# A change to a kernel

A Trainium2 kernel in raw Bass. Each change is traced through the code before it is run; then its result is given, and at the end why.

## The inputs

From the reference program:

~~~python
kernel_name = 'mk_dlrm_tower_d1_rec_r8_a99a77'
~~~

The reference program's inputs, by name, type and shape:

~~~text
dense_ctx: float32 [2048, 16]
ids: int32 [2048, 32]
tbl_0: float32 [125000, 64]
tbl_1: float32 [1000, 64]
tbl_2: float32 [1000, 64]
tbl_3: float32 [1000, 64]
tbl_4: float32 [12500, 64]
tbl_5: float32 [1250, 64]
tbl_6: float32 [12500, 64]
tbl_7: float32 [1250, 64]
tbl_8: float32 [1250, 64]
tbl_9: float32 [1000, 64]
tbl_10: float32 [1000, 64]
tbl_11: float32 [125000, 64]
tbl_12: float32 [12500, 64]
tbl_13: float32 [125000, 64]
tbl_14: float32 [12500, 64]
tbl_15: float32 [1000, 64]
tbl_16: float32 [1000, 64]
tbl_17: float32 [12500, 64]
tbl_18: float32 [12500, 64]
tbl_19: float32 [12500, 64]
tbl_20: float32 [1250, 64]
tbl_21: float32 [12500, 64]
tbl_22: float32 [1000, 64]
tbl_23: float32 [1000, 64]
tbl_24: float32 [1250, 64]
tbl_25: float32 [1000, 64]
tbl_26: float32 [1000, 64]
tbl_27: float32 [1000, 64]
tbl_28: float32 [1250, 64]
tbl_29: float32 [1250, 64]
tbl_30: float32 [1250, 64]
tbl_31: float32 [1000, 64]
W_top1: float32 [512, 512]
b_top1: float32 [512]
W_top2: float32 [512, 256]
b_top2: float32 [256]
W_top3: float32 [256, 1]
L0_rec_w: float32 [496, 64, 64]
~~~

## The kernel

This version passes the check below. Lines that stand in the diff are not repeated here, as marked.

~~~python
from contextlib import ExitStack
import concourse.bass as bass
from concourse import mybir
BATCH, FIELDS, EMBED, CTX = 2048, 32, 64, 16
HID1, HID2 = 512, 256
P = 128
TILE = 512
# ... lines 8 to 113 stand in the diff
    with ExitStack() as stack:
        def sb(name, shape, dt=F32):
            return stack.enter_context(nc.sbuf_tensor(name, shape, dt))
        def sem(name):
            return stack.enter_context(nc.semaphore(name))
        const_sb = sb("const_sb", [P, const.shape[1]])
        ident = const_sb[:, 0:P]
        sel_duo = const_sb[:, P:P + 62]
# ... lines 122 to 132 stand in the diff
        w1_sb = sb("w1_sb", [P, KTILES, HID1])
        w2_sb = sb("w2_sb", [P, HID1 // P, HID2])
        w3_sb = sb("w3_sb", [P, HID2 // P])
        b1_sb = sb("b1_sb", [P, HID1 // P])
        b2_sb = sb("b2_sb", [P, HID2 // P])
        main_ps = stack.enter_context(nc.psum_tensor("main_ps", [P, 2 * MAIN, TILE], F32))
        z_ps = stack.enter_context(nc.psum_tensor("z_ps", [P, TILE], F32))
        x_ps = stack.enter_context(nc.psum_tensor("x_ps", [P, TILE], F32))
        const_in = sem("const_in")
# ... lines 142 to 180 stand in the diff
                pool.indirect_dma_start(
                    out=emb[:, n % G_SLOTS, s, odd * EMBED:(odd + 1) * EMBED], out_offset=None,
# ... lines 183 to 223 stand in the diff
            for dst, src in ((w1_sb, w1), (w2_sb, w2)):
                sp.dma_start(dst[:, :, :], src).then_inc(mlp_in, 16)
# ... lines 226 to 326 stand in the diff
                    reduce_round(t, n)
                elif kind == "mlp":
# ... lines 329 to 394 stand in the diff
                    mlp(t, n)
def kernel(**inputs):
    import numpy as np
    import concourse.bacc as bacc
# ... lines 399 to 432 stand in the diff
        "b2": a["b_top2"].reshape(HID2 // P, P).T,
        "ctx": a["dense_ctx"].T,
    }
    for f in range(FIELDS):
        arrays[f"tbl_{f}"] = a[f"tbl_{f}"]
    arrays = {f"in_{k}": np.ascontiguousarray(v) for k, v in arrays.items()}
# ... lines 439 to 445 stand in the diff
~~~

## The check

Each version is built for the chip and then run in the instruction-level simulator with its race detector on. The run must end, and the outputs must be finite and agree with the reference within bounds. A version can fail by a data race, a semaphore race, a deadlock, NaN or inf, wrong values, a read of memory that it has not written, or a refusal by the build. The simulator fills memory that was never written with NaN and refuses most reads of bytes that still belong to an earlier tile. The race detector takes semaphore waits and drains, with what follows from them, as order. Queue order serves between TensorE's matmuls and transposes, except in the row-tile case below; on another engine it does not order a compute instruction's write after an earlier compute instruction's read, whatever the distance. It also counts as data races, when nothing orders them, two engines on one PSUM bank and 32-partition quadrant, reads included; two matmuls from different row tiles of one tiling mode into one bank and quadrant; and two Pool instructions in which different Q7 cores both read or both write the same 16 partitions, the cores being counted from each operand's start partition. A wait on an engine's compute instruction covers its earlier compute instructions. Most reads of SBUF or PSUM bytes last written under another tensor's name are refused, padding included.

## Change 1, to the kernel above

~~~diff
--- before.py
+++ after.py
@@ -8,106 +8,164 @@
 TILES = BATCH // TILE
 SUBS = TILE // P
 DUOS, QUADS = FIELDS // 2, FIELDS // 4
-HALF, BLOCK = EMBED // 2, 32
+PART, BLOCK = EMBED // 2, 32
 PAIRS = FIELDS * (FIELDS - 1) // 2
 KTILES = 4
 MLP_STEPS = HID1 // P + HID2 // P + 1
-GATHERS = 16 * 2 * SUBS
-def ahead(n):
-    return 2 if n < 10 else 3 if n < DUOS else G_SLOTS
 def pair_index(i, j):
+    i, j = min(i, j), max(i, j)
     return i * (FIELDS - 1) - i * (i - 1) // 2 + j - i - 1
-def order_pieces():
-    pieces = []
-    for m in range(DUOS - 1, 1, -1):
-        if m % 2 == 0:
-            pieces.append(("duo", m, m + 1))
-        pieces += [("low", m, q) for q in range(QUADS - 1, m // 2, -1)]
-    pieces.insert(len(pieces) - 2, ("duo", 0, 1))
-    return pieces + [("low", m, q) for q in range(QUADS - 1, 0, -1) for m in (1, 0)]
-SECOND = {"duo": "twin", "low": "high"}
-PIECES = order_pieces()
-ROUND = 4
-ROUNDS = 2 * len(PIECES) // ROUND
-UNITS = []
-for _r in range(ROUNDS):
-    _two = PIECES[2 * _r:2 * _r + 2]
-    UNITS += _two + [(SECOND[_k], _a, _b) for _k, _a, _b in _two]
+def order_groups():
+    low = []
+    for m in range(13, 1, -1):
+        low += [(m, q) for q in range(QUADS - 1, m // 2, -1)]
+    low += [(m, q) for q in range(QUADS - 1, 0, -1) for m in (1, 0)]
+    groups = [("low", low[k:k + 2]) for k in range(0, len(low), 2)]
+    for at, q in ((2, 7), (7, 5), (18, 3), (29, 1)):
+        groups.insert(at, ("star", (q, q - 1)))
+    return groups
+GROUPS = order_groups()
+NGROUP = len(GROUPS)
+SLOTS4 = 4
+def star_units(qa, qb):
+    a, b = [4 * qa + k for k in range(4)], [4 * qb + k for k in range(4)]
+    return [((a[2], (a[0], a[1])), (a[1], (a[0], a[3]))),
+            ((b[0], (b[2], b[3])), (b[1], (b[0], b[3]))),
+            ((b[2], (b[1], b[3])), (a[3], (a[0], a[2])))]
+UNITS = [(g, p) for g in range(NGROUP) for p in range(4 if GROUPS[g][0] == "low" else 3)]
 NUNIT = len(UNITS)
-def duos_of(u):
-    kind, m, q = UNITS[u]
-    return (m, q) if kind in ("duo", "twin") else (m, 2 * q, 2 * q + 1)
-def moved_of(u):
-    kind, m, q = UNITS[u]
-    return (m, q) if kind in ("duo", "twin") else (m,)
-FIRST_OF_DUO = [min(u for u in range(NUNIT) if m in duos_of(u)) for m in range(DUOS)]
-FINAL_OF_DUO = [max(u for u in range(NUNIT) if m in moved_of(u)) for m in range(DUOS)]
-FIRST_OF_QUAD = [min((u for u, (k, _, q) in enumerate(UNITS) if k == "low" and q == Q), default=-1) for Q in range(QUADS)]
-FINAL_OF_QUAD = [max((u for u, (k, _, q) in enumerate(UNITS) if k == "high" and q == Q), default=-1) for Q in range(QUADS)]
-ROUNDS_KT = ROUNDS // KTILES
+FIRST = [min((u for u, (g, _) in enumerate(UNITS) if g == k), default=NUNIT) for k in range(NGROUP + 1)]
+ROUNDS = [(t, g) for t in range(TILES) for g in range(NGROUP)]
+def unit0(G):
+    t, g = divmod(G, NGROUP)
+    return NUNIT * t + FIRST[g]
+def sources(u):
+    g, p = UNITS[u]
+    kind, what = GROUPS[g]
+    if kind == "low":
+        return (what[p % 2][0],)
+    return tuple(side[0] // 2 for side in star_units(*what)[p])
+def duos_needed(u):
+    g, p = UNITS[u]
+    kind, what = GROUPS[g]
+    if kind == "low":
+        m, q = what[p % 2]
+        return (m, 2 * q, 2 * q + 1)
+    return tuple({f // 2 for s, fs in star_units(*what)[p] for f in (s, *fs)})
+def quad_of(u):
+    g, p = UNITS[u]
+    return GROUPS[g][1][p % 2][1] if GROUPS[g][0] == "low" else None
+ALL_UNITS = range(NUNIT)
+FIRST_DUO = [min(u for u in ALL_UNITS if m in duos_needed(u)) for m in range(DUOS)]
+FIRST_SOURCE = [min(u for u in ALL_UNITS if m in sources(u)) for m in range(DUOS)]
+FINAL_DUO = [max(u for u in ALL_UNITS if m in (sources(u) if GROUPS[UNITS[u][0]][0] == "low" else duos_needed(u))) for m in range(DUOS)]
+FIRST_QUAD = [min((u for u in ALL_UNITS if quad_of(u) == q), default=-1) for q in range(QUADS)]
+FINAL_QUAD = [max((u for u in ALL_UNITS if quad_of(u) == q), default=-1) for q in range(QUADS)]
+STARS = [g for g in range(NGROUP) if GROUPS[g][0] == "star"]
+STAR_GROUP = {GROUPS[g][1][0]: g for g in STARS}
+FINAL_STAR = {q: FIRST[g] + 2 for q, g in STAR_GROUP.items()}
+ROUNDS_KT = NGROUP // KTILES
 W_SLOTS, W_PART = 64, 8
 W_PARTS = W_SLOTS // W_PART
+PARTS_TILE = NGROUP * SLOTS4 // W_PART
 MAIN = 3
-P_SLOTS = 16
+P_ROUNDS = 4
 PAST = 3
-LAG = 4
-E_SLOTS = 8
+E_SLOTS, MIX_SLOTS = 8, 4
 Q_SLOTS = 8
 G_SLOTS = 6
-FULL = [r for r in range(ROUNDS) if all(PIECES[2 * r + h][0] == "low" for h in range(2))]
-FOLDS = [(t, r) for t in range(TILES) for r in FULL if (t == TILES - 1 or r not in (9, 17, 25, 29)) and (t < TILES - 1 or r < ROUNDS - 3)]
-POOL_GATHERS = 4
-def z_row(u, x, n):
-    r, p = divmod(u, ROUND)
-    kt, rr = divmod(r, ROUNDS_KT)
-    return kt * P + 32 * (2 * (p % 2) + x) + 4 * rr + n + (2 if UNITS[u][0] == "twin" else 0)
+COMPARED = (13, 12, 11)
+CHUNK = 125
+TABLE_ROWS = {26: 1000, 27: 1000, 24: 1250, 25: 1000, 22: 1000, 23: 1000}
+OH_PAIRS = 4
+CHUNKS = {f: n // CHUNK for f, n in TABLE_ROWS.items()}
+COMPARED_FIELDS = [2 * m + x for m in COMPARED for x in range(2)]
+MOST_CHUNKS = max(CHUNKS.values())
+IOTA = {}
+for _n in sorted(set(CHUNKS.values())):
+    IOTA[_n] = sum(IOTA_N for IOTA_N in IOTA)
+OH_STEPS = [(m, k, [x for x in range(2) if k < CHUNKS[2 * m + x]]) for m in COMPARED
+            for k in range(max(CHUNKS[2 * m], CHUNKS[2 * m + 1]))]
+OH_MADE = [sum(len(OH_STEPS[j][2]) for j in range(i + 1)) for i in range(len(OH_STEPS))]
+ARRIVE = (13, 15, 12, 14, 11, *range(10, -1, -1))
+def foldable(g):
+    return GROUPS[g][0] == "low"
+MLP_AT = (6, 10, 14, 18, 22, 26, 30)
+V_FOLDS = [(t, g - 1) for t in range(1, TILES) for g in MLP_AT if foldable(g - 1)]
+UNFOLDED = {0: range(32), 1: (3, 11, 19, 27), 2: (3, 11, 19, 27), 3: (3, 11, 19, 27, 30, 31)}
+FOLDS = [(t, g) for t, g in ROUNDS if foldable(g) and g not in UNFOLDED[t] and (t, g) not in V_FOLDS]
+def z_row(rr, p, x, n, star):
+    return 32 * (2 * (p % 2) + x) + 4 * rr + n + (2 if star and p >= 2 else 0)
 def w1_rows():
-    rows, ctx = [0] * (KTILES * P), 0
-    for u, (kind, m, q) in enumerate(UNITS):
-        for x in range(2):
-            for n in range(4 if kind in ("low", "high") else 2):
-                if kind == "twin" and n == x:
-                    rows[z_row(u, x, n)] = PAIRS + ctx
+    rows = [0] * (KTILES * P)
+    ctx = 0
+    for g, (kind, what) in enumerate(GROUPS):
+        kt, rr = divmod(g, ROUNDS_KT)
+        if kind == "low":
+            for p, (m, q) in enumerate(what):
+                for x in range(2):
+                    for n in range(4):
+                        rows[kt * P + z_row(rr, p, x, n, False)] = pair_index(2 * m + x, 4 * q + n)
+        else:
+            for p, unit in enumerate(star_units(*what)):
+                for x, (s, fs) in enumerate(unit):
+                    for n, f in enumerate(fs):
+                        rows[kt * P + z_row(rr, p, x, n, True)] = pair_index(s, f)
+            for x in range(2):
+                for n in range(2):
+                    rows[kt * P + z_row(rr, 3, x, n, True)] = PAIRS + ctx
                     ctx += 1
-                elif kind == "twin":
-                    k = q if x == 0 else m
-                    rows[z_row(u, x, n)] = pair_index(2 * k, 2 * k + 1)
-                else:
-                    rows[z_row(u, x, n)] = pair_index(2 * m + x, 2 * q + n if kind == "duo" else 4 * q + n)
     return rows
-W1_ROWS = w1_rows()
-CTX_ROWS = [[(z % P, W1_ROWS[z] - PAIRS) for z in range(kt * P, kt * P + P) if W1_ROWS[z] >= PAIRS] for kt in range(KTILES)]
-DUO_ROUNDS = (-9, -7, -5, -3, -1, 1, 3, 5, 7, 9, 11, 13, 15, 17, 19, 21)
-MLP_ROUNDS = (6, 10, 14, 18, 22, 26, 30)
+DUO_AT = (-9, -7, -5, -3, -1, 1, 3, 5, 7, 9, 11, 13, 15, 17, 19, 21)
 def order_events():
     due = {}
+    def put(n, event):
+        due.setdefault(n, []).append(event)
     for t in range(TILES):
-        for j, r in enumerate(DUO_ROUNDS):
-            m = DUOS - 1 - j
-            at = t * NUNIT + ROUND * r if t else min(FIRST_OF_DUO[m] - (j > 6), ROUND * (r + 1) if j > 12 else NUNIT)
-            due.setdefault(at, []).append(("duo", t, m))
+        at, last = {}, 0
+        for m in ARRIVE if t == 0 else range(DUOS - 1, -1, -1):
+            j = DUOS - 1 - m
+            if t == 0:
+                n = max(min(FIRST_DUO[m] - 1, unit0(DUO_AT[j] + 1) if j > 12 else NUNIT), 0)
+            else:
+                n = min(unit0(NGROUP * t + DUO_AT[j]), NUNIT * t + FIRST_DUO[m])
+            at[m] = last = max(n, last)
+            put(at[m], ("duo", t, m))
+        for q in range(QUADS - 1, -1, -1):
+            g = STAR_GROUP[q if q % 2 else q + 1]
+            put(max(unit0(max(NGROUP * t + g - 2 - q % 2, 0)), at[2 * q], at[2 * q + 1]), ("mix", t, q))
         if t:
-            for n, r in enumerate(MLP_ROUNDS):
-                due.setdefault(t * NUNIT + ROUND * r, []).append(("mlp", t - 1, n))
+            for n, g in enumerate(MLP_AT):
+                put(unit0(NGROUP * t + g), ("mlp", t - 1, n))
     ev = []
-    for t in range(TILES):
-        for u in range(NUNIT):
-            ev += due.get(t * NUNIT + u, [])
+    for G, (t, g) in enumerate(ROUNDS):
+        for u in range(FIRST[g], FIRST[g + 1]):
+            ev += due.get(NUNIT * t + u, [])
             ev.append(("unit", t, u))
-            if u % ROUND == LAG - 1:
-                r = t * ROUNDS + u // ROUND - PAST
-                if r >= 0:
-                    ev.append(("reduce", r // ROUNDS, r % ROUNDS))
-                    if r % ROUNDS_KT == ROUNDS_KT - 1:
-                        ev.append(("z", r // ROUNDS, r % ROUNDS // ROUNDS_KT))
-    ev += [("reduce", TILES - 1, ROUNDS - k) for k in range(PAST, 0, -1)] + [("z", TILES - 1, KTILES - 1)]
+        ev.append(("end", t, g))
+        if G >= PAST:
+            pt, pg = ROUNDS[G - PAST]
+            ev.append(("reduce", pt, pg))
+            if pg % ROUNDS_KT == ROUNDS_KT - 1:
+                ev.append(("z", pt, pg // ROUNDS_KT))
+    ev += [("reduce", *ROUNDS[-k]) for k in range(PAST, 0, -1)] + [("z", TILES - 1, KTILES - 1)]
     return ev + [("mlp", TILES - 1, n) for n in range(MLP_STEPS)]
 EVENTS = order_events()
-EVICTED = {}
+EVICTED, MIXED, TRANSPOSED, KEPT = {}, {}, {}, {}
 for _e in EVENTS:
     if _e[0] in ("duo", "mlp"):
         EVICTED[_e] = len(EVICTED) + 1
-def dlrm_tower(nc, const, ids, wsrc, w1, w2, w3, b1, b2, ctx_t, tables, out):
+    if _e[0] == "duo":
+        TRANSPOSED[_e[1:]] = len(TRANSPOSED) + 1
+        if _e[2] > 1:
+            KEPT[_e[1:]] = len(KEPT) + 1
+    elif _e[0] == "mix":
+        MIXED[_e] = len(MIXED) + 1
+GATHERED_DUOS = [_e[1:] for _e in EVENTS if _e[0] == "duo" and (_e[1] or _e[2] not in COMPARED)]
+RING = {duo: n for n, duo in enumerate(GATHERED_DUOS)}
+DUO_GATHERS = 2 * SUBS
+FREE_ROUNDS, POOL_GATHERS = 20, 4
+def dlrm_tower(nc, const, ids, ids_c, wsrc, w1, w2, w3, b1, b2, ctx_t, tables, out):
     F32, I32 = mybir.dt.float32, mybir.dt.int32
     ALU, ACT = mybir.AluOpType, mybir.ActivationFunctionType
     LOW, UP = slice(0, EMBED), slice(EMBED, P)
@@ -122,11 +180,10 @@
         sel_quad = const_sb[:, P + 62:P + 122]
         idx = sb("idx", [P, TILES, FIELDS * SUBS], I32)
         emb = sb("emb", [P, G_SLOTS, SUBS, P])
-        e_t = sb("e_t", [P, E_SLOTS, TILE])
+        e_t = sb("e_t", [P, E_SLOTS + MIX_SLOTS, TILE])
         quad_t = sb("quad_t", [P, Q_SLOTS, 2, TILE])
         w_sb = sb("w_sb", [P, W_SLOTS, P])
-        prod = sb("prod", [P, 2 * P_SLOTS, TILE])
-        y_sb = sb("y_sb", [1, TILE])
+        prod = sb("prod", [P, 8 * P_ROUNDS, TILE])
         z_sb = sb("z_sb", [P, 2, KTILES, TILE])
         h1 = sb("h1", [P, HID1 // P, TILE])
         h2 = sb("h2", [P, HID2 // P, TILE])
@@ -142,39 +199,66 @@
         mlp_in = sem("mlp_in")
         ctx_in = sem("ctx_in")
         idx_in = [sem("idx_first"), sem("idx_rest")]
+        compare_in = [sem(f"compare_in{m}") for m in COMPARED]
         w_in = [sem(f"w_in{k}") for k in range(W_PARTS)]
         gathered = [sem(f"gathered{s}") for s in range(G_SLOTS)]
+        hot_made = sem("hot_made")
+        hot_used = sem("hot_used")
         transposed = sem("transposed")
         kept = sem("kept")
         evicted = sem("evicted")
+        mixed = sem("mixed")
         mains = sem("mains")
         products = sem("products")
         dma_folded = [sem(f"dma_folded{k}") for k in range(4)]
+        v_folded = sem("v_folded")
         reduced = sem("reduced")
         z_out = sem("z_out")
         mlp_ps = sem("mlp_ps")
         y_out = sem("y_out")
         block = stack.enter_context(nc.Block())
-        def duo_number(t, m):
-            return DUOS * t + DUOS - 1 - m
-        def e_duo(t, m, n=1):
-            s = duo_number(t, m) % E_SLOTS
-            return e_t[:, s:s + n, :]
+        def e_slot(m):
+            return (DUOS - 1 - m) % E_SLOTS
+        def e_duo(m):
+            return e_t[:, e_slot(m), :]
+        def two_of_e(first, second):
+            flat = e_t[:, :, :].rearrange("p s n -> p (s n)")
+            return bass.AP(e_t, TILE * first, [list(flat.ap[0]), [TILE * (second - first), 2], [1, TILE]])
+        def star_operand(qa, qb, p):
+            if p == 0:
+                return two_of_e(e_slot(2 * qa), E_SLOTS)
+            if p == 1:
+                return two_of_e(e_slot(2 * qb + 1), E_SLOTS + 1)
+            return two_of_e(E_SLOTS + 2, E_SLOTS + 3)
         def quad_slot(t, q):
             return ((QUADS - 1) * t + QUADS - 1 - q) % Q_SLOTS
         def mlp_bank(t, n):
             return main_ps[:, n, :] if t == TILES - 1 and n < 2 * MAIN else x_ps[:, :]
+        def prod_tile(G, p, x):
+            return 8 * (G % P_ROUNDS) + 2 * p + x
+        z_flat = z_sb[:, :, :, :].rearrange("p a k n -> p (a k n)")
+        h1_flat, h2_flat = h1[:, :, :].rearrange("p k n -> p (k n)"), h2[:, :, :].rearrange("p k n -> p (k n)")
+        homes = {26: (h1_flat, 0), 27: (h1_flat, 512), 25: (h1_flat, 1024), 22: (h1_flat, 1536), 23: (h2_flat, 0),
+                 24: (z_flat, TILE * len(COMPARED_FIELDS))}
+        def table(f):
+            home, at = homes[f]
+            return home[0:CHUNK, at:at + EMBED * CHUNKS[f]]
+        def compared_ids(f):
+            i = COMPARED_FIELDS.index(f)
+            return z_flat[:, TILE * i:TILE * i + TILE].bitcast(I32)
+        def hot(i, x):
+            return prod[0:CHUNK, 8 * (P_ROUNDS - 1) + 2 * (i % OH_PAIRS) + x, :]
         @block.gpsimd
         def _(pool):
             pool.wait_ge(idx_in[0], 16)
             pool.nop(nofuse=True)
             def gather(n, k):
-                t, m = n // DUOS, DUOS - 1 - n % DUOS
-                if n == DUOS and k == 0:
+                t, m = GATHERED_DUOS[n]
+                if k == 0 and t and GATHERED_DUOS[n - 1][0] == 0:
                     pool.wait_ge(idx_in[1], 16)
                     pool.nop(nofuse=True)
-                if n >= ahead(n) and k == 0:
-                    pool.wait_ge(transposed, n - ahead(n) + 1)
+                if k == 0 and n >= G_SLOTS:
+                    pool.wait_ge(transposed, TRANSPOSED[GATHERED_DUOS[n - G_SLOTS]])
                     pool.nop(nofuse=True)
                 odd, s = divmod(k, SUBS)
                 f = 2 * m + odd
@@ -183,41 +267,49 @@
                     in_=tables[f], in_offset=bass.IndirectOffsetOnAxis(
                         ap=idx[:, t, f * SUBS + s:f * SUBS + s + 1], axis=0),
                 ).then_inc(gathered[n % G_SLOTS], 16)
-            def fold(t, r):
-                n = FOLDS.index((t, r))
-                s = 2 * ((NUNIT * t + ROUND * r) % P_SLOTS)
-                pool.wait_ge(products, NUNIT * t + ROUND * (r + 1))
+            def fold(t, g):
+                n = FOLDS.index((t, g))
+                s = prod_tile(NGROUP * t + g, 0, 0)
+                pool.wait_ge(products, unit0(NGROUP * t + g + 1))
                 pool.nop(nofuse=True)
                 pool.dma_start(prod[:, s:s + 4, :].rearrange("p a n -> p (a n)"), prod[:, s + 4:s + 8, :].rearrange("p a n -> p (a n)"),
                                accum_op=ALU.add).then_inc(dma_folded[n % 4], 16)
-            todo = [(n, k) for n in range(TILES * DUOS) for k in range(2 * SUBS)]
+            todo = [(n, k) for n in range(len(GATHERED_DUOS)) for k in range(DUO_GATHERS)]
             seen = 0
             for kind, t, n in EVENTS:
-                if kind == "duo":
-                    seen = duo_number(t, n) + 1
-                elif kind == "unit" and n % ROUND == ROUND - 1:
-                    paced = t > 0 or n > 10 * ROUND
-                    room = len([g for g in todo if g[0] < seen + ahead(g[0])])
-                    for _ in range(min(room, POOL_GATHERS) if paced else room):
+                if kind == "duo" and (t, n) in RING:
+                    while todo and todo[0][0] <= RING[t, n]:
                         gather(*todo.pop(0))
-                    if (t, n // ROUND) in FOLDS:
-                        fold(t, n // ROUND)
-                    elif paced:
-                        pool.wait_ge(products, NUNIT * t + n + 1)
-                        pool.nop(nofuse=True)
+                    seen = RING[t, n] + 1
+                elif kind == "end":
+                    room = len([k for k in todo if k[0] < seen + G_SLOTS])
+                    for _ in range(room if NGROUP * t + n < FREE_ROUNDS else min(room, POOL_GATHERS)):
+                        gather(*todo.pop(0))
+                    if (t, n) in FOLDS:
+                        fold(t, n)
             for s in range(G_SLOTS):
-                pool.wait_ge(gathered[s], GATHERS * (TILES * DUOS // G_SLOTS))
+                pool.wait_ge(gathered[s], 16 * DUO_GATHERS * len([n for n in range(len(GATHERED_DUOS)) if n % G_SLOTS == s]))
         @block.sync
         def _(sp):
+            def load_weights(n):
+                if n >= W_PARTS:
+                    t, k = divmod(n - W_PARTS, PARTS_TILE)
+                    sp.wait_ge(mains, unit0(NGROUP * t + 2 * k + 2))
+                a, s = W_PART * (n % PARTS_TILE), W_PART * (n % W_PARTS)
+                sp.dma_start(w_sb[:, s:s + W_PART, :], wsrc[:, a:a + W_PART, :]).then_inc(w_in[n % W_PARTS], 16)
+            def load_compared(i):
+                m = COMPARED[i]
+                at = TILE * COMPARED_FIELDS.index(2 * m)
+                sp.dma_start(z_flat[:, at:at + 2 * TILE].bitcast(I32), ids_c[i:i + 1, :].partition_broadcast(P)).then_inc(compare_in[i], 16)
+                for f in (2 * m, 2 * m + 1):
+                    sp.dma_start(table(f), tables[f].rearrange("(p k) e -> p (k e)", p=CHUNK)).then_inc(compare_in[i], 16)
             sp.dma_start(idx[:, 0, :], ids[:, 0, :]).then_inc(idx_in[0], 16)
             sp.dma_start(const_sb[:, :], const).then_inc(const_in, 16)
-            def load_weights(n):
-                if n >= W_PARTS:
-                    sp.wait_ge(mains, W_PART * (n - W_PARTS + 1))
-                a, s = W_PART * n % NUNIT, W_PART * (n % W_PARTS)
-                sp.dma_start(w_sb[:, s:s + W_PART, :], wsrc[:, a:a + W_PART, :]).then_inc(w_in[n % W_PARTS], 16)
+            load_compared(0)
+            load_compared(1)
             load_weights(0)
-            sp.wait_ge(gathered[0], GATHERS)
+            load_compared(2)
+            sp.wait_ge(gathered[0], 16 * DUO_GATHERS)
             for n in range(1, W_PARTS):
                 load_weights(n)
             sp.dma_start(idx[:, 1:, :], ids[:, 1:, :]).then_inc(idx_in[1], 16)
@@ -226,101 +318,129 @@
             for dst, src in ((w3_sb, w3), (b1_sb, b1), (b2_sb, b2)):
                 sp.dma_start(dst[:, :], src).then_inc(mlp_in, 16)
             for kind, t, n in EVENTS:
-                if kind == "unit" and n % W_PART == W_PART - 1 and NUNIT * t + n + W_SLOTS < NUNIT * TILES:
-                    load_weights((NUNIT * t + n) // W_PART + W_PARTS)
+                if kind == "end":
+                    part = PARTS_TILE * t + n // 2 + W_PARTS
+                    if n % 2 and part < PARTS_TILE * TILES:
+                        load_weights(part)
                 elif kind == "z":
-                    if CTX_ROWS[n]:
+                    for i, g in enumerate(STARS):
+                        kt, rr = divmod(g, ROUNDS_KT)
+                        if kt != n:
+                            continue
                         sp.wait_ge(z_out, KTILES * t + n + 1)
-                    for row, f in CTX_ROWS[n]:
-                        sp.dma_start(z_sb[row:row + 1, t % 2, n, :], ctx_t[f:f + 1, t * TILE:(t + 1) * TILE]).then_inc(ctx_in, 16)
+                        for x in range(2):
+                            row, f = z_row(rr, 3, x, 0, True), 4 * i + 2 * x
+                            sp.dma_start(z_sb[row:row + 2, t % 2, n, :], ctx_t[f:f + 2, t * TILE:(t + 1) * TILE]).then_inc(ctx_in, 16)
                 elif kind == "mlp" and n == MLP_STEPS - 1:
                     sp.wait_ge(evicted, EVICTED["mlp", t, n])
-                    sp.dma_start(out[:, t * TILE:(t + 1) * TILE], y_sb[:, :]).then_inc(y_out, 16)
+                    sp.dma_start(out[:, t * TILE:(t + 1) * TILE], h1[0:1, 0, :]).then_inc(y_out, 16)
             sp.wait_ge(y_out, 16 * TILES)
         @block.tensor
         def _(pe):
-            def transpose_duo(t, m):
-                n = duo_number(t, m)
-                pe.wait_ge(gathered[n % G_SLOTS], GATHERS * (n // G_SLOTS + 1))
-                before = EVICTED["duo", t, m] - 1
+            def x_ps_free(event):
+                before = EVICTED[event] - 1
                 if before:
                     pe.wait_ge(evicted, before)
+            def transpose_duo(t, m):
+                n = RING[t, m]
+                pe.wait_ge(gathered[n % G_SLOTS], 16 * DUO_GATHERS * (n // G_SLOTS + 1))
+                x_ps_free(("duo", t, m))
                 for s in range(SUBS):
                     last = nc.tensor.transpose(x_ps[:, s * P:(s + 1) * P], emb[:, n % G_SLOTS, s, :], ident)
                 last.then_inc(transposed, 1)
+            def select_duo(m):
+                pe.wait_ge(compare_in[COMPARED.index(m)], 3 * 16)
+                x_ps_free(("duo", 0, m))
+                mine = [i for i, step in enumerate(OH_STEPS) if step[0] == m]
+                for i in mine:
+                    _, k, xs = OH_STEPS[i]
+                    pe.wait_ge(hot_made, OH_MADE[i])
+                    for x in xs:
+                        f = 2 * m + x
+                        last = nc.tensor.matmul(x_ps[EMBED * x:EMBED * x + EMBED, :], table(f)[:, EMBED * k:EMBED * k + EMBED], hot(i, x),
+                                                start=(k == 0), stop=(k == CHUNKS[f] - 1))
+                    last.then_inc(hot_used, 1)
+                pe.wait_ge(hot_used, mine[-1] + 1)
+                pe.nop(nofuse=True).then_inc(transposed, 1)
             def main_products(t, u):
-                kind, m, q = UNITS[u]
-                for d in range(DUOS):
-                    if FIRST_OF_DUO[d] == u:
+                n = NUNIT * t + u
+                g, p = UNITS[u]
+                for d in range(DUOS - 1, -1, -1):
+                    if FIRST_SOURCE[d] == u:
                         if d > 1:
-                            pe.wait_ge(kept, (DUOS - 2) * t + DUOS - d)
+                            pe.wait_ge(kept, KEPT[t, d])
                         else:
                             pe.wait_ge(evicted, EVICTED["duo", t, d])
-                if u % W_PART == 0:
-                    n = (NUNIT * t + u) // W_PART
-                    pe.wait_ge(w_in[n % W_PARTS], 16 * (n // W_PARTS + 1))
-                done = NUNIT * t + u - MAIN + 1
-                if done > 0:
-                    pe.wait_ge(products, done)
-                slot = 2 * ((NUNIT * t + u) % MAIN)
-                even, odd = (e_duo(t, m + 1), e_duo(t, m)) if kind == "twin" else (e_duo(t, m), e_duo(t, m))
-                nc.tensor.matmul(main_ps[:, slot, :], w_sb[LOW, u % W_SLOTS, :], even[LOW, 0, :], start=True, stop=True)
-                nc.tensor.matmul(main_ps[:, slot + 1, :], w_sb[UP, u % W_SLOTS, :], odd[UP, 0, :], start=True, stop=True)\
-                  .then_inc(mains, 1)
-            def reduce_round(t, r):
-                kt = r // ROUNDS_KT
-                if r % ROUNDS_KT == 0 and KTILES * t + kt > 0:
+                if g % 2 == 0 and p == 0:
+                    part = PARTS_TILE * t + g // 2
+                    pe.wait_ge(w_in[part % W_PARTS], 16 * (part // W_PARTS + 1))
+                if n >= MAIN:
+                    pe.wait_ge(products, n - MAIN + 1)
+                slot, w = 2 * (n % MAIN), (NGROUP * SLOTS4 * t + SLOTS4 * g + p) % W_SLOTS
+                kind, what = GROUPS[g]
+                if kind == "low":
+                    low = up = what[p % 2][0]
+                else:
+                    low, up = (side[0] // 2 for side in star_units(*what)[p])
+                nc.tensor.matmul(main_ps[:, slot, :], w_sb[LOW, w, :], e_duo(low)[LOW, :], start=True, stop=True)
+                nc.tensor.matmul(main_ps[:, slot + 1, :], w_sb[UP, w, :], e_duo(up)[UP, :], start=True, stop=True).then_inc(mains, 1)
+            def reduce_round(t, g):
+                G = NGROUP * t + g
+                kt, rr = divmod(g, ROUNDS_KT)
+                if rr == 0 and KTILES * t + kt > 0:
                     pe.wait_ge(z_out, KTILES * t + kt)
-                pe.wait_ge(products, NUNIT * t + ROUND * (r + 1))
-                whole = (t, r) not in FOLDS
-                if not whole:
-                    n = FOLDS.index((t, r))
+                pe.wait_ge(products, unit0(G + 1))
+                star = GROUPS[g][0] == "star"
+                if (t, g) in V_FOLDS:
+                    pe.wait_ge(v_folded, V_FOLDS.index((t, g)) + 1)
+                    units = 2
+                elif (t, g) in FOLDS:
+                    n = FOLDS.index((t, g))
                     pe.wait_ge(dma_folded[n % 4], 16 * (n // 4 + 1))
-                rr = r % ROUNDS_KT
-                for p in range(ROUND if whole else 2):
-                    kind, slot = UNITS[ROUND * r + p][0], 2 * ((NUNIT * t + ROUND * r + p) % P_SLOTS)
+                    units = 2
+                else:
+                    units = 3 if star else 4
+                for p in range(units):
+                    if star:
+                        s = 2 * rr + (p >= 2)
+                        lhs = sel_duo[:, 30 - 2 * s:62 - 2 * s]
+                    else:
+                        lhs = sel_quad[:, 28 - 4 * rr:60 - 4 * rr]
                     for x in range(2):
-                        g = 2 * (p % 2) + x
-                        if kind in ("low", "high"):
-                            lhs = sel_quad[:, 28 - 4 * rr:60 - 4 * rr]
-                        else:
-                            s = 2 * rr + (kind == "twin")
-                            lhs = sel_duo[:, 30 - 2 * s:62 - 2 * s]
-                        last = nc.tensor.matmul(z_ps[32 * g:32 * g + 32, :], lhs, prod[:, slot + x, :], start=(rr == 0 and p < 2),
-                                                stop=(rr == ROUNDS_KT - 1 and p >= 2 * whole))
+                        q = 2 * (p % 2) + x
+                        last = nc.tensor.matmul(z_ps[32 * q:32 * q + 32, :], lhs, prod[:, prod_tile(G, p, x), :], start=(rr == 0 and p < 2),
+                                                stop=(rr == ROUNDS_KT - 1 and p + 2 >= units))
                 last.then_inc(reduced, 1)
             def mlp(t, n):
                 bank = mlp_bank(t, n)
                 if t == 0 and n == 0:
                     pe.wait_ge(mlp_in, 5 * 16)
-                if n == 0:
-                    pe.wait_ge(ctx_in, 16 * CTX * (t + 1))
                 pe.wait_ge(evicted, EVICTED["mlp", t, 0] - 1 if t == TILES - 1 and n else EVICTED["mlp", t, n] - 1)
                 if t == TILES - 1:
                     pe.wait_ge(products, NUNIT * TILES)
-                if n < HID1 // P:
-                    w, x, m = w1_sb, z_sb[:, t % 2], n
-                elif n < MLP_STEPS - 1:
-                    w, x, m = w2_sb, h1, n - HID1 // P
-                else:
-                    w, x, m = w3_sb, h2, 0
-                depth = HID2 // P if x is h2 else KTILES
+                depth = HID2 // P if n == MLP_STEPS - 1 else KTILES
                 for k in range(depth):
-                    if n == 0 and k in (0, KTILES - 1):
-                        pe.wait_ge(z_out, KTILES * (t + 1) - (k == 0))
-                    if n == HID1 // P:
-                        pe.wait_ge(evicted, EVICTED["mlp", t, k])
-                    if x is h2:
+                    if n < HID1 // P:
+                        if n == 0 and k in (0, KTILES - 1):
+                            pe.wait_ge(z_out, KTILES * (t + 1) - (k == 0))
+                            pe.wait_ge(ctx_in, 16 * 2 * (len(STARS) * t + len([g for g in STARS if k or g // ROUNDS_KT < KTILES - 1])))
+                        lhs, rhs, dst = w1_sb[:, k, n * P:(n + 1) * P], z_sb[:, t % 2, k, :], bank
+                    elif n < MLP_STEPS - 1:
+                        m = n - HID1 // P
+                        if m == 0:
+                            pe.wait_ge(evicted, EVICTED["mlp", t, k])
+                        lhs, rhs, dst = w2_sb[:, k, m * P:(m + 1) * P], h1[:, k, :], bank
+                    else:
                         pe.wait_ge(evicted, EVICTED["mlp", t, HID1 // P + k])
-                        lhs, dst = w3_sb[:, k:k + 1], bank[0:1, :]
-                    else:
-                        lhs, dst = w[:, k, m * P:(m + 1) * P], bank[:, :]
-                    last = nc.tensor.matmul(dst, lhs, x[:, k, :], start=(k == 0), stop=(k == depth - 1))
+                        lhs, rhs, dst = w3_sb[:, k:k + 1], h2[:, k, :], bank[0:1, :]
+                    last = nc.tensor.matmul(dst, lhs, rhs, start=(k == 0), stop=(k == depth - 1))
                 last.then_inc(mlp_ps, 1)
             pe.wait_ge(const_in, 16)
             for kind, t, n in EVENTS:
-                if kind == "duo":
+                if kind == "duo" and (t, n) in RING:
                     transpose_duo(t, n)
+                elif kind == "duo":
+                    select_duo(n)
                 elif kind == "unit":
                     main_products(t, n)
                 elif kind == "reduce":
@@ -329,66 +449,114 @@
                     mlp(t, n)
         @block.vector
         def _(dve):
-            for t in range(TILES):
-                for u, (kind, m, q) in enumerate(UNITS):
-                    n = NUNIT * t + u
-                    dve.wait_ge(mains, n + 1)
-                    if n >= P_SLOTS:
-                        dve.wait_ge(reduced, (n - P_SLOTS) // ROUND + 1)
-                    if kind == "twin":
-                        e_q = e_duo(t, q, 2)
-                    elif kind == "duo":
-                        e_q = e_duo(t, q).to_broadcast([P, 2, TILE])
-                    else:
-                        h = int(kind == "high")
-                        if FIRST_OF_QUAD[q] == u:
-                            dve.wait_ge(evicted, EVICTED["duo", t, 2 * q])
-                        e_q = quad_t[:, quad_slot(t, q), h:h + 1, :].to_broadcast([P, 2, TILE])
-                    slot, s = 2 * (n % MAIN), 2 * (n % P_SLOTS)
-                    nc.vector.tensor_tensor(prod[:, s:s + 2, :], main_ps[:, slot:slot + 2, :], e_q, ALU.mult)\
-                      .then_inc(products, 1)
+            def compare_duo(m):
+                if m == COMPARED[0]:
+                    dve.wait_ge(const_in, 16)
+                dve.wait_ge(compare_in[COMPARED.index(m)], 3 * 16)
+                for i, (d, k, xs) in enumerate(OH_STEPS):
+                    if d != m:
+                        continue
+                    if i >= OH_PAIRS:
+                        dve.wait_ge(hot_used, i - OH_PAIRS + 1)
+                    for x in xs:
+                        f = 2 * m + x
+                        at = P + 122 + IOTA[CHUNKS[f]] + k
+                        nc.vector.tensor_scalar(hot(i, x), compared_ids(f)[0:CHUNK, :], const_sb[0:CHUNK, at:at + 1], None, ALU.is_equal)\
+                          .then_inc(hot_made, 1)
+            def product(t, u):
+                n = NUNIT * t + u
+                g, p = UNITS[u]
+                G = NGROUP * t + g
+                kind, what = GROUPS[g]
+                dve.wait_ge(mains, n + 1)
+                if p == 0 and G >= P_ROUNDS:
+                    dve.wait_ge(reduced, G - P_ROUNDS + 1)
+                elif p == 0 and G == P_ROUNDS - 1:
+                    dve.wait_ge(hot_used, len(OH_STEPS))
+                if kind == "star":
+                    if p == 0:
+                        dve.wait_ge(mixed, MIXED["mix", t, what[1]])
+                    e_q = star_operand(*what, p)
+                else:
+                    q = what[p % 2][1]
+                    if FIRST_QUAD[q] == u:
+                        dve.wait_ge(evicted, max(EVICTED["duo", t, 2 * q], EVICTED["duo", t, 2 * q + 1]))
+                    e_q = quad_t[:, quad_slot(t, q), p // 2:p // 2 + 1, :].to_broadcast([P, 2, TILE])
+                slot, s = 2 * (n % MAIN), prod_tile(G, p, 0)
+                nc.vector.tensor_tensor(prod[:, s:s + 2, :], main_ps[:, slot:slot + 2, :], e_q, ALU.mult).then_inc(products, 1)
+                if (t, g) in V_FOLDS and p == 3:
+                    dve.wait_ge(products, n + 1)
+                    s = prod_tile(G, 0, 0)
+                    nc.vector.tensor_tensor(prod[:, s:s + 4, :], prod[:, s:s + 4, :], prod[:, s + 4:s + 8, :], ALU.add).then_inc(v_folded, 1)
+            for kind, t, n in EVENTS:
+                if kind == "duo" and (t, n) not in RING:
+                    compare_duo(n)
+                elif kind == "unit":
+                    product(t, n)
         @block.scalar
         def _(act):
             def keep_duo(t, m):
-                act.wait_ge(transposed, duo_number(t, m) + 1)
-                past = duo_number(t, m) - E_SLOTS
-                if past >= 0:
-                    act.wait_ge(products, NUNIT * (past // DUOS) + FINAL_OF_DUO[DUOS - 1 - past % DUOS] + 1)
-                last = nc.scalar.activation(e_duo(t, m)[:, 0, :], x_ps[:, :], ACT.Copy)
+                act.wait_ge(transposed, TRANSPOSED[t, m])
+                if DUOS - 1 - m >= E_SLOTS:
+                    act.wait_ge(products, NUNIT * t + FINAL_DUO[m + E_SLOTS] + 1)
+                elif t:
+                    act.wait_ge(products, NUNIT * (t - 1) + FINAL_DUO[m - E_SLOTS] + 1)
+                last = nc.scalar.activation(e_duo(m), x_ps[:, :], ACT.Copy)
                 q = m // 2
-                if q > 0:
+                if m > 1:
                     last.then_inc(kept, 1)
                     gone, r = divmod((QUADS - 1) * t + QUADS - 1 - q - Q_SLOTS, QUADS - 1)
                     if gone >= 0 and m % 2:
-                        act.wait_ge(products, NUNIT * gone + FINAL_OF_QUAD[QUADS - 1 - r] + 1)
+                        act.wait_ge(products, NUNIT * gone + FINAL_QUAD[QUADS - 1 - r] + 1)
                     for h in range(2):
                         for x in range(2):
-                            rows, to = EMBED * x + HALF * h, EMBED * (m % 2) + BLOCK * x
-                            last = nc.scalar.activation(quad_t[to:to + BLOCK, quad_slot(t, q), h, :], x_ps[rows:rows + HALF, :], ACT.Copy)
+                            rows, to = EMBED * x + PART * h, EMBED * (m % 2) + BLOCK * x
+                            last = nc.scalar.activation(quad_t[to:to + BLOCK, quad_slot(t, q), h, :], x_ps[rows:rows + PART, :], ACT.Copy)
                 last.then_inc(evicted, 1)
+            def mix_quad(t, q):
+                first, pair = q % 2 == 1, q if q % 2 else q + 1
+                act.wait_ge(evicted, max(EVICTED["duo", t, 2 * q], EVICTED["duo", t, 2 * q + 1]))
+                if pair < QUADS - 1:
+                    act.wait_ge(products, NUNIT * t + FINAL_STAR[pair + 2] + 1)
+                elif t:
+                    act.wait_ge(products, NUNIT * (t - 1) + FINAL_STAR[1] + 1)
+                a, b = e_duo(2 * q), e_duo(2 * q + 1)
+                one, other = (0, 3) if first else (1, 2)
+                one, other = e_t[:, E_SLOTS + one, :], e_t[:, E_SLOTS + other, :]
+                nc.scalar.activation(one[LOW, :], a[LOW, :], ACT.Copy)
+                nc.scalar.activation(one[UP, :], b[UP, :], ACT.Copy)
+                if first:
+                    nc.scalar.activation(other[LOW, :], a[LOW, :], ACT.Copy)
+                    last = nc.scalar.activation(other[UP, :], b[LOW, :], ACT.Copy)
+                else:
+                    nc.scalar.activation(other[LOW, :], a[UP, :], ACT.Copy)
+                    last = nc.scalar.activation(other[UP, :], b[UP, :], ACT.Copy)
+                last.then_inc(mixed, 1)
             def z_tile(t, kt):
-                act.wait_ge(reduced, ROUNDS * t + ROUNDS_KT * (kt + 1))
+                act.wait_ge(reduced, NGROUP * t + ROUNDS_KT * (kt + 1))
                 if kt == 0 and t > 1:
                     act.wait_ge(mlp_ps, MLP_STEPS * (t - 2) + HID1 // P)
                 nc.scalar.activation(z_sb[:, t % 2, kt, :], z_ps[:, :], ACT.Copy).then_inc(z_out, 1)
             def mlp(t, n):
                 if t == 0 and n == 0:
                     act.wait_ge(mlp_in, 5 * 16)
+                if t > 0 and n == 0:
+                    act.wait_ge(y_out, 16 * t)
                 act.wait_ge(mlp_ps, MLP_STEPS * t + n + 1)
                 bank = mlp_bank(t, n)
                 if n < HID1 // P:
-                    ins = nc.scalar.activation(h1[:, n, :], bank[:, :], ACT.Relu, bias=b1_sb[:, n:n + 1])
+                    ins = nc.scalar.activation(h1[:, n, :], bank, ACT.Relu, bias=b1_sb[:, n:n + 1])
                 elif n < MLP_STEPS - 1:
                     m = n - HID1 // P
-                    ins = nc.scalar.activation(h2[:, m, :], bank[:, :], ACT.Relu, bias=b2_sb[:, m:m + 1])
+                    ins = nc.scalar.activation(h2[:, m, :], bank, ACT.Relu, bias=b2_sb[:, m:m + 1])
                 else:
-                    if t > 0:
-                        act.wait_ge(y_out, 16 * t)
-                    ins = nc.scalar.activation(y_sb[:, :], bank[0:1, :], ACT.Copy)
+                    ins = nc.scalar.activation(h1[0:1, 0, :], bank[0:1, :], ACT.Copy)
                 ins.then_inc(evicted, 1)
             for kind, t, n in EVENTS:
                 if kind == "duo":
                     keep_duo(t, n)
+                elif kind == "mix":
+                    mix_quad(t, n)
                 elif kind == "z":
                     z_tile(t, n)
                 elif kind == "mlp":
@@ -399,34 +567,35 @@
     from concourse.bass_utils import run_bass_kernel_spmd
     nc = bacc.Bacc("TRN2", target_bir_lowering=False, num_devices=1)
     a = {k: np.asarray(v) for k, v in inputs.items()}
-    const = np.zeros((P, P + 122), np.float32)
+    const = np.zeros((P, P + 122 + sum(IOTA_N for IOTA_N in IOTA)), np.float32)
     const[:, :P] = np.eye(P, dtype=np.float32)
     const[:EMBED, P + 30] = 1
     const[EMBED:, P + 31] = 1
     for n in range(4):
         const[BLOCK * n:BLOCK * n + BLOCK, P + 62 + 28 + n] = 1
+    for n, at in IOTA.items():
+        const[:, P + 122 + at:P + 122 + at + n] = np.arange(P)[:, None] * n + np.arange(n)
     pair = a["L0_rec_w"]
-    w = np.zeros((P, NUNIT, P), np.float32)
-    for u, (kind, m, q) in enumerate(UNITS):
-        for x in range(2):
-            rows = slice(EMBED * x, EMBED * x + EMBED)
-            if kind == "duo":
-                for n in range(2):
-                    w[rows, u, EMBED * n:EMBED * n + EMBED] = pair[pair_index(2 * m + x, 2 * q + n)]
-            elif kind == "twin":
-                if x == 0:
-                    w[rows, u, EMBED:] = pair[pair_index(2 * q, 2 * q + 1)]
-                else:
-                    w[rows, u, :EMBED] = pair[pair_index(2 * m, 2 * m + 1)].T
-            else:
-                h = HALF * (kind == "high")
+    def between(s, f):
+        return pair[pair_index(s, f)] if s < f else pair[pair_index(s, f)].T
+    w = np.zeros((P, NGROUP * SLOTS4, P), np.float32)
+    for u, (g, p) in enumerate(UNITS):
+        kind, what = GROUPS[g]
+        if kind == "low":
+            (m, q), h = what[p % 2], PART * (p // 2)
+            for x in range(2):
                 for n in range(4):
-                    w[rows, u, BLOCK * n:BLOCK * n + BLOCK] = pair[pair_index(2 * m + x, 4 * q + n)][:, h:h + HALF]
+                    w[EMBED * x:EMBED * x + EMBED, SLOTS4 * g + p, BLOCK * n:BLOCK * n + BLOCK] = between(2 * m + x, 4 * q + n)[:, h:h + PART]
+        else:
+            for x, (s, fs) in enumerate(star_units(*what)[p]):
+                for n, f in enumerate(fs):
+                    w[EMBED * x:EMBED * x + EMBED, SLOTS4 * g + p, EMBED * n:EMBED * n + EMBED] = between(s, f)
     arrays = {
         "const": const,
         "ids": a["ids"].reshape(TILES, SUBS, P, FIELDS).transpose(2, 0, 3, 1).reshape(P, TILES, FIELDS * SUBS),
+        "ids_c": np.stack([a["ids"][:TILE, 2 * m:2 * m + 2].T.reshape(2 * TILE) for m in COMPARED]),
         "w": w,
-        "w1": a["W_top1"][W1_ROWS].reshape(KTILES, P, HID1).transpose(1, 0, 2),
+        "w1": a["W_top1"][w1_rows()].reshape(KTILES, P, HID1).transpose(1, 0, 2),
         "w2": a["W_top2"].reshape(HID1 // P, P, HID2).transpose(1, 0, 2),
         "w3": a["W_top3"].reshape(HID2 // P, P).T,
         "b1": a["b_top1"].reshape(HID1 // P, P).T,
@@ -439,7 +608,7 @@
     ap = {k: nc.dram_tensor(k, v.shape, mybir.dt.from_np(v.dtype), kind="ExternalInput").ap()
           for k, v in arrays.items()}
     out = nc.dram_tensor("out_y", (1, BATCH), mybir.dt.float32, kind="ExternalOutput").ap()
-    dlrm_tower(nc, ap["in_const"], ap["in_ids"], ap["in_w"], ap["in_w1"], ap["in_w2"], ap["in_w3"], ap["in_b1"],
+    dlrm_tower(nc, ap["in_const"], ap["in_ids"], ap["in_ids_c"], ap["in_w"], ap["in_w1"], ap["in_w2"], ap["in_w3"], ap["in_b1"],
                ap["in_b2"], ap["in_ctx"], [ap[f"in_tbl_{f}"] for f in range(FIELDS)], out)
     r = run_bass_kernel_spmd(nc, [arrays], core_ids=[0])
     return r.results[0]["out_y"].reshape(BATCH, 1)
~~~

### Trace

1. The hunks, in the diff's order.
 - Header: rounds become 28 "low" groups plus 4 "star" groups (NUNIT 28*4+4*3 = 124). One-hot selection is added for duos 13, 12 and 11 of tile 0, with new event and fold lists.
 - Buffers: `e_t` grows to 12 slots, `prod` stays at 32 tiles, `y_sb` goes, and `const_sb` gains 18 columns.
 - Semaphores: `compare_in`, `hot_made`, `hot_used`, `mixed` and `v_folded` are new.
 - Pool: the gather ring uses RING, and folds change.
 - SP: compared tables load into h1, h2 and z_sb. Context loads become two-row DMAs, and y leaves from `h1[0:1, 0, :]`.
 - PE: `select_duo`, star products, and a split wait on `ctx_in`.
 - DVE: `compare_duo`, star operands, folds. ACT: `mix_quad`, new waits.
 - Host: const, ids_c, w and w1 are repacked.

2. Space in bytes per partition: const 1072, idx 2048, emb 12288, e_t 24576, quad_t 32768, w_sb 32768, prod 65536, z_sb 16384, h1 8192, h2 4096, w1 8192, w2 4096, three small tensors about 96. The sum is 212112. The Trainium skill's SBUF page gives about 208 KiB usable, 212992. It fits, with y_sb gone.

3. Do the borrowed homes overlap? The ids occupy z_flat 0..3071. Table 24 has 10 chunks, 640 elements from 3072 to 3711, below 4096. The four tables in h1 take 512 each, ending at 2048; table 23 takes 512 of h2's 1024. They are written and read under their own tensors' names. IOTA is {8: 0, 10: 8}, so 18 columns hold `p*n + k`, matching `"(p k) e -> p (k e)"`.

4. One-hot ring: 26 steps (8, 10, 8) use prod tiles 24..31. Step 4 waits `hot_used` for 1, so step 0 is consumed first. PE waits `OH_MADE[i]`, cumulative on one engine. Round 3 owns the same tiles, and `dve.wait_ge(hot_used, len(OH_STEPS))` precedes its first product. Duo 11 is due at unit 3 and round 3 starts at unit 11, so no cycle forms. The two fields write x_ps partitions 0-63 and 64-127, so their starts clear different quadrants, and every operand begins at row 0. The PE nop increments `transposed` only after `hot_used` shows the last matmul done.

5. Are the homes released? The first z_tile waits `reduced` for 8. That follows round 3's products, which follow all compares and selects. h1 writes wait `mlp_ps`, which covers the earlier table reads on PE. These close.

6. Star algebra, quad a: units give (2;0,1), (1;0,3), (3;0,2), all six pairs. Quad b gives (0;2,3), (1;0,3), (2;1,3), also six. Mix slots hold 0=[a0;a3], 1=[b0;b3], 2=[b1;b3], 3=[a0;a2], exactly what `star_operand` selects. Each x=0 source is an even field in LOW and each x=1 source an odd field in UP. The values are right.

7. Can keep_duo overwrite an e slot that mix_quad, on the same queue, still reads? keep_duo waits products through FINAL_DUO, which includes every star needing the duo; that star's first product waited on both mixes through `mixed`. Slot timing: duo 11 of the next tile is due at round 31 of this one, while duo 3's last use is star 29. Duo 9 is due at round 3, after round 31. Mix slots for quad 7 of the next tile are due at round 31 and wait for star 29. No deadlock.

8. prod reuse waits `reduced` for G-3; the events give reduce G-4 at the end of round G-1, so it is met. Pool fold n+4 lies at least four rounds after fold n, so products for it follow PE's wait on fold n: the four `dma_folded` semaphores never mix. The DVE fold waits its own `products` before reading, and PE waits `v_folded`.

9. Gather ring: 61 duos. Gather n waits TRANSPOSED of n-6, so a slot's semaphore gets its next increments only after PE's wait. Weight parts: 16 per tile, and a reload waits `mains` for both rounds of the old part. These also close.

10. y: the row in h1 is written after `mlp_ps` shows layer 3 done, hence after h1's last readers. The next tile's first ReLU waits `y_out` for 16*t, and the next store is issued after that.

11. Context rows. Stars stand at groups 2, 7, 18 and 29, thus kt 0, 0, 2, 3. Each star issues two DMAs with `.then_inc(ctx_in, 16)`, eight per tile. The old code waited once per tile for the full total. Now the wait is `pe.wait_ge(ctx_in, 16 * 2 * (len(STARS) * t + len([... if k or g // ROUNDS_KT < KTILES - 1])))`: for t = 0, 96 at k = 0 and 128 at k = 3.

12. Can the 96 be met by the wrong six? SP issues DMAs 7 and 8 after `sp.wait_ge(z_out, ...)` reaches 4. Nothing there waits for DMAs 1 to 6 on `ctx_in`. ACT's z_tile for kt 3 waits only `reduced`, and those matmuls do not wait for context. For t = 0 PE reaches the k = 0 wait in round 6 of tile 1, while the z event of kt 3 comes after round 2, so all eight DMAs can be in flight. Six counts of 16 can include star 29's two while a row of kt 2 is missing.

13. Does the shared SP queue save it? The Trainium skill's DMA page says HWDGE completion is not FIFO per issuing engine, and that two DMAs in flight on one semaphore can pass an intermediate wait early. So no. The later wait for 128 is complete, but k = 0, 1 and 2 matmuls have already read z_sb by then. The next tile's increments cannot join in: its kt 0 z_out follows its reduce rounds, queued on PE after this mlp.

14. Weighing: slots, algebra, space and deadlock checks close. The one open place is the partial `ctx_in` wait, met in tile 0's mlp and repeated for every tile, with a consequent race on z_sb's context rows. A detector that gave DMAs of one queue completion order would let it through; the stated orders are only waits and drains. The forecast is a semaphore race on `ctx_in`.

Verdict before the run: it fails with a semaphore race (chance of passing: 36 in 100).

### Result

The version failed with a semaphore race.

~~~text
SemaphoreRace: PE (I-2993) waits for semaphore $102 ctx_in >= 96, which can be met by SP (I-1831) (incremented it to 16), SP (I-1832) (incremented it to 32), SP (I-1834) (incremented it to 48), SP (I-1835) (incremented it to 64), SP (I-1853) (incremented it to 80), SP (I-1854) (incremented it to 96) and also by SP (I-1834) (incremented it to 48), SP (I-1835) (incremented it to 64), SP (I-1853) (incremented it to 80), SP (I-1854) (incremented it to 96), SP (I-1864) (incremented it to 112), SP (I-1865) (incremented it to 128): on hardware the wait may pass after either.
~~~

## Trying a fix

Step 12 of the trace found this fault. PE I-2993 is its 96 wait. I-1831 and I-1832 are star 2's rows, I-1864 and I-1865 star 29's, whose increments can replace the former pair. The `kt` 3 rows need a semaphore of their own.

~~~diff
--- before.py
+++ after.py
@@ -198,5 +198,5 @@
         const_in = sem("const_in")
         mlp_in = sem("mlp_in")
-        ctx_in = sem("ctx_in")
+        ctx_in = [sem("ctx_early"), sem("ctx_last")]
         idx_in = [sem("idx_first"), sem("idx_rest")]
         compare_in = [sem(f"compare_in{m}") for m in COMPARED]
@@ -331,5 +331,5 @@
                         for x in range(2):
                             row, f = z_row(rr, 3, x, 0, True), 4 * i + 2 * x
-                            sp.dma_start(z_sb[row:row + 2, t % 2, n, :], ctx_t[f:f + 2, t * TILE:(t + 1) * TILE]).then_inc(ctx_in, 16)
+                            sp.dma_start(z_sb[row:row + 2, t % 2, n, :], ctx_t[f:f + 2, t * TILE:(t + 1) * TILE]).then_inc(ctx_in[int(n == KTILES - 1)], 16)
                 elif kind == "mlp" and n == MLP_STEPS - 1:
                     sp.wait_ge(evicted, EVICTED["mlp", t, n])
@@ -424,5 +424,5 @@
                         if n == 0 and k in (0, KTILES - 1):
                             pe.wait_ge(z_out, KTILES * (t + 1) - (k == 0))
-                            pe.wait_ge(ctx_in, 16 * 2 * (len(STARS) * t + len([g for g in STARS if k or g // ROUNDS_KT < KTILES - 1])))
+                            pe.wait_ge(ctx_in[int(k > 0)], 16 * 2 * (t + 1) * len([g for g in STARS if (g // ROUNDS_KT == KTILES - 1) == (k > 0)]))
                         lhs, rhs, dst = w1_sb[:, k, n * P:(n + 1) * P], z_sb[:, t % 2, k, :], bank
                     elif n < MLP_STEPS - 1:
~~~

Each wait now counts every increment so far on its semaphore: 96 per tile for stars 2, 7 and 18, 32 per tile for star 29. The next tile's rows follow its `z_out`, whose reduces PE queues after the wait. Only one semaphore is added, no buffer space, and the waits keep their places, so no new cycle forms. The remaining risk is a second fault behind the first in this large change; the rings recounted so far close. Chance of passing: 83 in 100.

The patched version passed the check.

The run confirms the cure; the patched version was not run on a chip. Each of the two `ctx_in` waits now asks for a full total, so no subset meets it, and the split between `kt` 0 to 2 and `kt` 3 is kept; nothing is given up. The forecast's "whose reduces PE queues after the wait" is not true of all: rounds 0 to 2 are reduced before it, rounds 3 to 7 after.

## Why change 1 failed

The deciding rule is in the DMA page of the Trainium skill: completion is not FIFO per issuing engine, and DMAs in flight that share a semaphore can pass an intermediate wait early. A chip could therefore read stale rows. The earlier kernel put all its rows on one semaphore too, but waited for the full `16 * CTX * (t + 1)`, which no subset meets.

The trace in hindsight. The forecast before the first run was right, and by the reported cause. Step 12 decided it, after step 11 had computed 96 against 128, and step 13 supplied the rule. Step 12 illustrated with a missing `kt` 2 row, while the message leaves out star 2's rows in `kt` 0; both follow from the same partial wait. The result settles step 14's doubt: the detector does not take SP's DMAs as completing in queue order. Step 13 is loose in one detail: the next tile's `kt` 0 `z_out` rests on some reduce rounds that PE runs before this mlp, but also on later ones, so the conclusion stands. The patched version passed, so no second fault that the check can see was hidden behind this one.

To carry over. When a wait for the full count of several DMAs is split into an earlier partial wait, check whether each DMA of the later part on the same semaphore is ordered after that wait, or after the increments it counts; where neither holds, the partial count does not say which data landed.
